# A change to a kernel

A Trainium2 kernel in Tile for eight cores. Each change is traced through the code before it is run; then its result is given, and at the end why.

## The inputs

From the reference program:

~~~python
kernel_name = 'mk_prb_d1_jaxref_r8_b8db9f'
~~~

The reference program's inputs, by name, type and shape, before any split over the cores:

~~~text
L0_attn_x: bfloat16 [4, 512, 256]
L0_attn_Wq: bfloat16 [256, 256]
L0_attn_Wk: bfloat16 [256, 16]
L0_attn_Wv: bfloat16 [256, 16]
L0_attn_Wo: bfloat16 [256, 256]
L0_attn_bo: bfloat16 [256]
L0_ffn_router_w: bfloat16 [256, 64]
L0_ffn_router_bias: bfloat16 [64]
L0_ffn_wg: bfloat16 [64, 256, 64]
L0_ffn_wu: bfloat16 [64, 256, 64]
L0_ffn_wd: bfloat16 [64, 64, 256]
L0_ffn_swg: bfloat16 [2, 256, 256]
L0_ffn_swu: bfloat16 [2, 256, 256]
L0_ffn_swd: bfloat16 [2, 256, 256]
~~~

## The kernel

This version passes the check below.

~~~python
import numpy as np
import ml_dtypes
import concourse.bass as bass
import concourse.tile as tile
from concourse import mybir
from concourse.libnrt import (
    PhysicalAddress,
    get_dma_mask_from_physical,
    logical_to_physical_core_id,
)
F32 = mybir.dt.float32
BF16 = mybir.dt.bfloat16
ALU = mybir.AluOpType
ACTF = mybir.ActivationFunctionType
AX = mybir.AxisListType
BF = ml_dtypes.bfloat16
def input_shard_spec():
    return {
        "L0_attn_x": (("core_a", "core_b"), None, None),
        "L0_attn_Wq": (None, "hbm"),
        "L0_attn_Wo": ("hbm", None),
        "L0_ffn_wg": ("hbm", None, None),
        "L0_ffn_wu": ("hbm", None, None),
        "L0_ffn_wd": ("hbm", None, None),
        "L0_ffn_swg": ("hbm", None, None),
        "L0_ffn_swu": ("hbm", None, None),
        "L0_ffn_swd": ("hbm", None, None),
    }
def _constants():
    ident = np.eye(128, dtype=np.float32)
    q = np.arange(128)[:, None] % 64
    sel = (np.arange(64)[None, :] > q).astype(np.float32)
    kk = np.arange(128)[:, None]
    j = np.arange(64)[None, :]
    mask_t = np.where((kk > j) & (kk <= j + 64), 3e38, 0.0)
    before = np.zeros((128, 64), np.float32)
    before[17::32] = -1e9
    packed = np.concatenate([ident, sel, mask_t, before], axis=1).astype(BF)
    inv = np.exp(-np.log(np.float32(10000.0)) * (np.arange(0, 8, 2, dtype=np.float32) / 8)).astype(np.float32)
    pos = np.arange(512, dtype=np.float32)
    th = (pos[:, None] * inv[None, :]).astype(np.float64)
    c, s = np.cos(th), np.sin(th)
    tab = np.concatenate([c, c, np.ones((512, 8)), -s, s], axis=1).astype(np.float32)
    tab = tab.reshape(4, 128, 24).transpose(1, 0, 2).copy()
    return packed, tab
def kernel(tc: tile.TileContext, ins: dict, outs: list) -> None:
    nc = tc.nc
    x, Wq, Wk, Wv, Wo, bo = (ins["L0_attn_" + n] for n in ("x", "Wq", "Wk", "Wv", "Wo", "bo"))
    rw, rb, wg, wu, wd, swg, swu, swd = (
        ins["L0_ffn_" + n]
        for n in ("router_w", "router_bias", "wg", "wu", "wd", "swg", "swu", "swd")
    )
    out = outs[0]
    packed_np, tab_np = _constants()
    packed_d = nc.inline_tensor(packed_np, name="packed_c")
    tab_d = nc.inline_tensor(tab_np, name="rope_c")
    with (
        tc.sbuf_pool(name="main", bufs=1) as mp,
        tc.sbuf_pool(name="ffn", bufs=3) as fp,
        tc.psum_pool(name="psf", bufs=4) as psf,
        tc.psum_pool(name="psa", bufs=4) as psa,
    ):
        def T(shape, dt, name):
            return mp.tile(shape, dt, name=name)
        xs = T([128, 4, 256], BF16, "xs")
        consts = T([128, 320], BF16, "consts")
        wqk = T([128, 2, 144], BF16, "wqk")
        def load_x(eng, h):
            eng.dma_start(
                xs[:, 2 * h : 2 * h + 2, :],
                x[0, h * 256 : h * 256 + 256].rearrange("(i p) d -> p i d", p=128),
            )
        load_x(nc.sync, 0)
        nc.scalar.dma_start(consts[:], packed_d[:])
        load_x(nc.sync, 1)
        nc.scalar.dma_start(wqk[:, :, 0:128], Wq.rearrange("(p k) c -> p k c", k=2))
        nc.gpsimd.dma_start(wqk[:, :, 128:144], Wk.rearrange("(p k) c -> p k c", k=2))
        tab = T([128, 4, 24], F32, "tab")
        nc.gpsimd.dma_start(tab[:], tab_d[:])
        ident = consts[:, 0:128]
        sel = consts[:, 128:192].bitcast(mybir.dt.uint16)
        maskt = consts[:, 192:256]
        before = consts[:, 256:320]
        wr = T([128, 2, 64], BF16, "wr")
        nc.sync.dma_start(wr[:], rw.rearrange("(p k) e -> p k e", k=2))
        wv = T([128, 2, 16], BF16, "wv")
        nc.sync.dma_start(wv[:], Wv.rearrange("(p k) c -> p k c", k=2))
        rbt = T([128, 64], BF16, "rbt")
        nc.sync.dma_start(rbt[:], rb[:].partition_broadcast(128))
        me = nc.sync.partition_id()
        mine = bass.ds((nc.vector.partition_id() % 2) * 32, 32)
        swg_s = T([128, 2, 256], BF16, "swg_s")
        swu_s = T([128, 2, 256], BF16, "swu_s")
        swd_s = T([128, 2, 256], BF16, "swd_s")
        wu_s = [T([128, 2, 16, 64], BF16, f"wu_s{a}") for a in range(2)]
        wg_s = [T([128, 2, 16, 64], BF16, f"wg_s{a}") for a in range(2)]
        wd_s = [T([128, 8, 256], BF16, f"wd_s{a}") for a in range(2)]
        wo_s = T([128, 256], BF16, "wo_s")
        bo_b = T([128, 256], BF16, "bo_b")
        nc.sync.dma_start(swu_s[:], swu[0].rearrange("(p k) h -> p k h", k=2))
        def load_up(dst, src, a):
            for k in range(2):
                nc.sync.dma_start(
                    dst[a][:, k, :, :],
                    src[a * 16 : a * 16 + 16].rearrange("e (p k) f -> k p e f", k=2)[k],
                )
        load_up(wu_s, wu, 0)
        load_up(wu_s, wu, 1)
        nc.sync.dma_start(bo_b[:], bo[:].partition_broadcast(128))
        nc.sync.dma_start(swg_s[:], swg[0].rearrange("(p k) h -> p k h", k=2))
        load_up(wg_s, wg, 0)
        load_up(wg_s, wg, 1)
        nc.sync.dma_start(wo_s[:], Wo[:, :])
        nc.sync.dma_start(swd_s[:], swd[0].rearrange("(s p) d -> p s d", p=128))
        for a in range(2):
            nc.sync.dma_start(
                wd_s[a][:],
                wd[a * 16 : a * 16 + 16].rearrange("e (fi t) d -> (e fi) t d", fi=8),
            )
        xnT = T([128, 2, 576], BF16, "xnT")
        qpad = T([128, 4, 8, 32], BF16, "qpad")
        kpad = T([128, 4, 4, 32], BF16, "kpad")
        mpad = T([128, 8, 4, 32], BF16, "mpad")
        kT = T([128, 576], BF16, "kT")
        vsb = T([128, 8, 20], BF16, "vsb")
        ones = T([128, 128], BF16, "ones")
        mhalf = T([128, 2], F32, "mhalf")
        warm = T([128, 2], F32, "warm")
        nc.gpsimd.memset(mhalf[:], -0.5)
        nc.scalar.activation(warm[:], mhalf[:], ACTF.Exp)
        nc.gpsimd.memset(ones[:], 1.0)
        nc.gpsimd.memset(xnT[:, :, 0:64], 0.0)
        nc.gpsimd.tensor_copy(kT[:, 0:64], before)
        nc.gpsimd.memset(vsb[:, :, 16:17], 1.0)
        zero = T([128, 512], BF16, "zero")
        nc.vector.memset(zero[:], 0.0)
        nc.vector.memset(mpad[:], 0.0)
        nc.vector.memset(qpad[:], 0.0)
        nc.vector.memset(qpad[:, :, :, 17:18], 1.0)
        nc.vector.memset(kpad[:], 0.0)
        ra = [T([128, 2, 9, 16], F32, f"ra{ip}") for ip in range(2)]
        rbm = [T([128, 2, 9, 16], F32, f"rbm{ip}") for ip in range(2)]
        for ip in range(2):
            nc.vector.memset(rbm[ip][:, :, :, 8:16], 0.0)
        nc.vector.memset(kpad[:, :, :, 16:17], 4.0)
        hot = psf.tile([128, 512], F32, name="hot", tag="f")
        for _ in range(5):
            nc.tensor.matmul(hot[:], zero[:, 0:128], zero[:], start=True, stop=True)
        st = T([128, 4, 6], F32, "st")
        mv = T([128, 4, 2], F32, "mv")
        rstd = T([128, 4], F32, "rstd")
        nmr = T([128, 4], F32, "nmr")
        vpe = T([128, 4], F32, "vpe")
        negm = T([128, 4], F32, "negm")
        xn = T([128, 4, 256], BF16, "xn")
        xT = T([128, 2, 512], BF16, "xT")
        plg = psa.tile([128, 448], F32, name="plg", tag="sc")
        pv = plg[:, 320:448].rearrange("p (b d) -> p b d", d=16)
        plg = plg[:, 0:320].rearrange("p (i e) -> p i e", e=64)
        wqc = T([128, 2, 144], BF16, "wqc")
        wq_h = wqc[:].rearrange("p k (h d) -> p k h d", d=16)
        tabr = T([128, 4, 24], F32, "tabr")
        cT = [T([128, 512], BF16, f"cT{a}") for a in range(2)]
        pqs_ = []
        def turn(src, dst, off, ip):
            pt = psf.tile([128, 2, 2, 128], BF16, name="ptx", tag="f")
            for ii in range(2):
                for k in range(2):
                    nc.tensor.transpose(
                        pt[:, k, ii, :],
                        src[:, ip * 2 + ii, :].rearrange("p (d k) -> p k d", k=2)[:, k, :],
                        ident,
                    )
            nc.scalar.copy(
                dst[:, :, off + ip * 256 : off + 256 + ip * 256], pt[:].rearrange("p k i t -> p k (i t)")
            )
        def proj(ip):
            pq = psa.tile([128, 2, 216], F32, name="pq", tag="sc")
            pqs_.append(pq)
            for ii in range(2):
                i = ip * 2 + ii
                for k in range(2):
                    xk = xT[:, k, i * 128 : 128 + i * 128]
                    nc.tensor.matmul(
                        pq[:, ii, 0:144], xk, wqc[:, k, :],
                        start=ii + k == 0, stop=k == 1, skip_group_check=True,
                    )
                    nc.tensor.matmul(
                        pq[:, ii, 144:216].rearrange("p (h s d) -> p h s d", s=2, d=4),
                        xk,
                        wq_h[:, k, :, 0:8].rearrange("p h (s d) -> p h s d", s=2)[:, :, ::-1, :],
                        start=False, stop=k == 1, skip_group_check=True,
                    )
            for i in (2 * ip, 2 * ip + 1):
                for k in range(2):
                    nc.tensor.matmul(
                        plg[:, i, :], xT[:, k, i * 128 : (i + 1) * 128], wr[:, k, :], start=k == 0, stop=k == 1
                    )
        def stats(h):
            hs = slice(2 * h, 2 * h + 2)
            for i in (2 * h, 2 * h + 1):
                nc.vector.bn_stats(st[:, i, :], xs[:, i, :])
            for i in (2 * h, 2 * h + 1):
                nc.vector.bn_aggr(mv[:, i, :], st[:, i, :])
            nc.vector.tensor_scalar(vpe[:, hs], mv[:, hs, 1], 1e-5, None, ALU.add)
            nc.gpsimd.tensor_tensor(rstd[:, hs], vpe[:, hs], mhalf[:], ALU.pow)
            nc.vector.tensor_scalar(negm[:, hs], mv[:, hs, 0], -1.0, None, ALU.mult)
            return nc.gpsimd.tensor_tensor(nmr[:, hs], negm[:, hs], rstd[:, hs], ALU.mult)
        def norm(i):
            nc.vector.tensor_scalar(
                xn[:, i, :], xs[:, i, :], mv[:, i, 0:1], rstd[:, i : i + 1], ALU.subtract, ALU.mult
            )
        def rope_scale(ip):
            il = slice(ip * 2, ip * 2 + 2)
            nc.vector.tensor_tensor(
                tabr[:, il, :], tab[:, il, :], rstd[:, il].unsqueeze(2).to_broadcast([128, 2, 24]), ALU.mult
            )
        def rope(ip):
            il = slice(ip * 2, ip * 2 + 2)
            pqa = pqs_[ip][:, :, 0:144].rearrange("p i (h d) -> p i h d", d=16)
            pqs = pqs_[ip][:, :, 144:216].rearrange("p i (h d) -> p i h d", d=8)
            nc.vector.tensor_tensor(
                ra[ip][:], pqa, tabr[:, il, 0:16].unsqueeze(2).to_broadcast([128, 2, 9, 16]), ALU.mult
            )
            nc.vector.tensor_tensor(
                rbm[ip][:, :, :, 0:8], pqs, tabr[:, il, 16:24].unsqueeze(2).to_broadcast([128, 2, 9, 8]), ALU.mult
            )
            nc.vector.tensor_tensor(
                kpad[:, il, :, 0:16],
                ra[ip][:, :, 8:9, :].to_broadcast([128, 2, 4, 16]),
                rbm[ip][:, :, 8:9, :].to_broadcast([128, 2, 4, 16]),
                ALU.add,
            )
            nc.vector.tensor_tensor(
                qpad[:, il, :, 0:16], ra[ip][:, :, 0:8, :], rbm[ip][:, :, 0:8, :], ALU.add
            )
        def lhs(ws, sh, t, k):
            if t < 2:
                return sh[:, k, t * 128 : (t + 1) * 128]
            a, tt = divmod(t - 2, 8)
            return ws[a][:, k, :, :].rearrange("p e (fi t) -> p (e fi) t", fi=8)[:, :, tt]
        uT = [T([128, 512], BF16, f"uT{t}") for t in range(18)]
        hT = [T([128, 512], BF16, f"hT{t}") for t in range(18)]
        def up(t, halves=(0, 1), pu=None):
            if pu is None:
                pu = psf.tile([128, 512], F32, name="pu", tag="f")
            for h in halves if t < 2 else (0,):
                cs = slice(h * 256, h * 256 + 256) if t < 2 else slice(0, 512)
                for k in range(2):
                    nc.tensor.matmul(
                        pu[:, cs], lhs(wu_s, swu_s, t, k), xnT[:, k, 64 + cs.start : 64 + cs.stop],
                        start=k == 0, stop=k == 1,
                    )
            return pu
        late = (9, 11, 13, 15, 17)
        def evac(t, pu):
            if t in late:
                nc.vector.tensor_tensor(uT[t][:], pu[:], cT[(t - 2) // 8][:], ALU.mult)
                return
            nc.scalar.copy(uT[t][:], pu[:])
            if t >= 2:
                nc.gpsimd.tensor_tensor(uT[t][:], uT[t][:], cT[(t - 2) // 8][:], ALU.mult)
        turn(xs, xT, 0, 0)
        turn(xs, xT, 0, 1)
        pcm = psa.tile([128, 144], F32, name="pcm", tag="sc")
        for k in range(2):
            nc.tensor.matmul(pcm[:], ones[:], wqk[:, k, :], start=k == 0, stop=k == 1)
        for k in range(2):
            nc.tensor.matmul(plg[:, 4, :], ones[:], wr[:, k, :], start=k == 0, stop=k == 1)
        with tc.manual_schedule(engines={mybir.EngineType.DVE, mybir.EngineType.Pool}):
            stats(0)
            pw = stats(1)
            norm(0)
            nc.scalar.activation(xn[:, 1, :], xs[:, 1, :], ACTF.Identity, bias=nmr[:, 1:2], scale=rstd[:, 1:2])
            turn(xn, xnT, 64, 0)
            nc.vector.scalar_tensor_tensor(
                wqc[:], pcm[:].unsqueeze(1).to_broadcast([128, 2, 144]), -1.0 / 256.0, wqk[:], ALU.mult, ALU.add
            )
            rope_scale(0)
            norm(2)
            norm(3)
            rope_scale(1)
            proj(0)
            rope(0)
            turn(xn, xnT, 64, 1)
            proj(1)
            rope(1)
            pus = [up(t, (0,)) for t in range(2)]
            for t in range(2):
                up(t, (1,), pus[t])
        lgs = T([128, 5, 64], F32, "lgs")
        nc.scalar.copy(lgs[:], plg)
        for b in range(8):
            for k in range(2):
                nc.tensor.matmul(
                    pv[:, b, :], xnT[:, k, b * 64 : b * 64 + 128], wv[:, k, :], start=k == 0, stop=k == 1
                )
        nc.scalar.copy(vsb[:, :, 0:16], pv)
        qT1 = [T([128, 4, 128], BF16, f"qT1{h}") for h in range(2)]
        qT2 = [T([128, 4, 128], BF16, f"qT2{h}") for h in range(2)]
        def qh(i, j):
            return qpad[:, i, 4 * j : 4 * j + 4, :].rearrange("p h d -> p (h d)")
        def turn_q(hf):
            pt = psa.tile([128, 6, 128], BF16, name="ptq", tag="sc")
            for ii in range(2):
                nc.tensor.transpose(
                    pt[:, 4 + ii, :], kpad[:, hf * 2 + ii, :, :].rearrange("p r d -> p (r d)"), ident
                )
            for ii in range(2):
                for j in range(2):
                    nc.tensor.transpose(
                        pt[:, 2 * ii : 2 * ii + 2, j * 64 : j * 64 + 64], qh(hf * 2 + ii, j), ident
                    )
            nc.scalar.mul(
                kT[:, 64 + hf * 256 : 320 + hf * 256], pt[:, 4:6, :].rearrange("p i t -> p (i t)"), 0.25
            )
            nc.scalar.copy(qT1[hf][:], pt[:, 0:4, :])
        turn_q(0)
        for t in range(2):
            evac(t, pus[t])
        turn_q(1)
        S4 = [128, 4, 64]
        lg = T(S4, F32, "lg")
        lb = T(S4, F32, "lb")
        m8 = T([128, 4, 8], F32, "m8")
        nlmax = T([128, 4], F32, "nlmax")
        ex = T(S4, F32, "ex")
        den = T([128, 4], F32, "den")
        cdup = T([128, 4, 2, 16, 8], BF16, "cdup")
        nc.gpsimd.tensor_tensor(
            lb[:], lgs[:, 4:5, :].to_broadcast(S4), nmr[:].unsqueeze(2).to_broadcast(S4), ALU.mult
        )
        nc.gpsimd.tensor_tensor(lg[:], lgs[:, 0:4, :], rstd[:].unsqueeze(2).to_broadcast(S4), ALU.mult)
        nc.gpsimd.tensor_tensor(lg[:], lg[:], lb[:], ALU.add)
        nc.gpsimd.tensor_tensor(lb[:], lg[:], rbt[:].unsqueeze(1).to_broadcast(S4), ALU.add)
        def router_top():
            nc.vector.tensor_reduce(nlmax[:], lg[:], axis=AX.X, op=ALU.max, negate=True)
            for i in range(4):
                nc.vector.max(m8[:, i, :], lb[:, i, :])
            for i in range(4):
                nc.scalar.activation(ex[:, i, :], lg[:, i, :], ACTF.Exp, bias=nlmax[:, i : i + 1])
        def router_weights():
            for i in range(4):
                nc.vector.scalar_tensor_tensor(
                    ex[:, i, :], lb[:, i, :], m8[:, i, 3:4], ex[:, i, :], ALU.is_ge, ALU.mult,
                    accum_out=den[:, i : i + 1],
                )
            nc.vector.reciprocal(den[:], den[:])
            for i in range(4):
                dst = cdup[:, i, :, :, :].rearrange("p a e f -> p (a e) f")
                src = ex[:, i, mine].unsqueeze(2).to_broadcast([128, 32, 8])
                nc.vector.tensor_scalar(dst, src, den[:, i : i + 1], None, ALU.mult)
        def router_transpose(a):
            pt = psa.tile([128, 512], BF16, name="ptc", tag="sc")
            for i in range(4):
                nc.tensor.transpose(
                    pt[:, i * 128 : (i + 1) * 128],
                    cdup[:, i, a, :, :].rearrange("p e f -> p (e f)"),
                    ident,
                )
            nc.scalar.copy(cT[a][:], pt[:])
        PT = [T([128, 4, 4, 128], BF16, f"PT{hf}") for hf in range(2)]
        asb = T([128, 8, 4, 16], BF16, "asb")
        aT = T([128, 512], BF16, "aT")
        def score_max(hf):
            for gp in (0, 2):
                ps = [psa.tile([128, 4, 128], F32, name="ps", tag="sc") for _ in range(2)]
                for bi in range(4):
                    b = hf * 4 + bi
                    for g in (gp, gp + 1):
                        nc.tensor.matmul(
                            ps[g - gp][:, bi, :],
                            qT1[hf][32 * g : 32 * g + 32, bi, :],
                            kT[32 * g : 32 * g + 32, b * 64 : b * 64 + 128],
                            start=True, stop=True,
                        )
                for g in (gp, gp + 1):
                    nc.vector.copy_predicated(
                        ps[g - gp][:, :, 64:128],
                        sel.unsqueeze(1).to_broadcast([128, 4, 64]),
                        ps[g - gp][:, :, 0:64],
                    )
                    nc.vector.tensor_reduce(
                        mpad[:, hf * 4 : hf * 4 + 4, g, 16], ps[g - gp][:, :, 64:128],
                        axis=AX.X, op=ALU.max, negate=True,
                    )
        def fold_max(hf):
            pt = psa.tile([128, 4, 2, 64], F32, name="ptm", tag="sc")
            for ii in range(2):
                for j in range(2):
                    nc.tensor.matmul(
                        pt[:, 2 * ii : 2 * ii + 2, j, :], qh(hf * 2 + ii, j), ident,
                        start=ii + j == 0, stop=False, skip_group_check=True,
                    )
            for bi in range(4):
                nc.tensor.matmul(
                    pt[:, bi, :, :],
                    mpad[:, hf * 4 + bi, :, :].rearrange("p g d -> p (g d)"),
                    ident, start=False, stop=True, skip_group_check=True,
                )
            nc.scalar.copy(qT2[hf][:], pt[:].rearrange("p b j q -> p b (j q)"))
        def probs(hf):
            for gp in (0, 2):
                ps = [psa.tile([128, 4, 128], F32, name="pst", tag="sc") for _ in range(2)]
                for bi in range(4):
                    b = hf * 4 + bi
                    for g in (gp, gp + 1):
                        nc.tensor.matmul(
                            ps[g - gp][:, bi, :],
                            kT[32 * g : 32 * g + 32, b * 64 : b * 64 + 128],
                            qT2[hf][32 * g : 32 * g + 32, bi, :],
                            start=True, stop=True,
                        )
                for g in (gp, gp + 1):
                    last = nc.scalar.activation(PT[hf][:, g, :, :], ps[g - gp][:], ACTF.Exp)
                pr = PT[hf][:, g - 1 : g + 1, :, :].rearrange("p g b (j q) -> p (g b j) q", j=2)
                nc.vector.tensor_tensor(
                    pr, pr, maskt.unsqueeze(1).to_broadcast([128, 16, 64]), ALU.min
                )
            return last
        def attend(hf):
            po = psa.tile([128, 4, 4, 17], F32, name="po", tag="sc")
            for bi in range(4):
                b = hf * 4 + bi
                for g in range(4):
                    nc.tensor.matmul(
                        po[:, bi, g, :], PT[hf][:, g, bi, :], vsb[:, b, 0:17], start=True, stop=True
                    )
            rec = T([128, 4, 4], F32, f"rec{hf}")
            nc.vector.reciprocal(rec[:], po[:, :, :, 16])
            nc.vector.tensor_tensor(
                asb[:, hf * 4 : hf * 4 + 4, :, :],
                po[:, :, :, 0:16],
                rec[:].unsqueeze(3).to_broadcast([128, 4, 4, 16]),
                ALU.mult,
            )
            pa = psa.tile([128, 4, 64], F32, name="pa", tag="sc")
            for bi in range(4):
                for j in range(2):
                    nc.tensor.matmul(
                        pa[64 * j : 64 * j + 64, bi, :],
                        asb[:, hf * 4 + bi, :, :].rearrange("p g d -> p (g d)"),
                        ident[:, 64 * j : 64 * j + 64],
                        start=True, stop=True,
                    )
            nc.scalar.copy(aT[:, hf * 256 : hf * 256 + 256], pa[:].rearrange("p b q -> p (b q)"))
        score_max(0)
        router_top()
        fold_max(0)
        score_max(1)
        router_weights()
        router_transpose(0)
        router_transpose(1)
        probs(0)
        fold_max(1)
        last_exp = probs(1)
        xh = T([128, 4, 256], F32, "xh")
        boh = T([128, 256], F32, "boh")
        recv = [T([128, 8, 256], BF16, f"recv{i}") for i in range(4)]
        with tc.issue_after(pw.ins):
            nc.gpsimd.tensor_scalar(boh[:], bo_b[:], 0.5, None, ALU.mult)
            for i in range(4):
                nc.gpsimd.tensor_scalar(xh[:, i, :], xs[:, i, :], 0.5, None, ALU.mult)
                nc.gpsimd.tensor_tensor(xh[:, i, :], xh[:, i, :], boh[:], ALU.add)
            for i in range(4):
                nc.gpsimd.memset(recv[i][:, :, :].bitcast(F32), 0.0)
        for t in range(2, 18):
            if t not in late:
                evac(t, up(t))
        outv = out.rearrange("c (i p) d -> i p c d", p=128)
        recv = [recv0[:] for recv0 in recv]
        pieces = [(0, 0, 256), (1, 0, 256), (2, 0, 256), (3, 0, 128), (3, 128, 256)]
        with tc.collective(
            replica_groups=[list(range(8))],
            shared_outs=recv,
            sems=5,
        ) as cc:
            pos = {}
            def down(n, t):
                i, lo, hi = pieces[n]
                if t == 0:
                    pos[n] = psa.tile([128, 256], F32, name=f"pout{n}", tag="sc")
                w = swd_s[:, t, lo:hi] if t < 2 else wd_s[(t - 2) // 8][:, (t - 2) % 8, lo:hi]
                nc.tensor.matmul(
                    pos[n][:, lo:hi], hT[t][:, i * 128 : i * 128 + 128], w, start=t == 0, stop=False
                )
            def project(n):
                i, lo, hi = pieces[n]
                nc.tensor.matmul(
                    pos[n][:, lo:hi], aT[:, i * 128 : i * 128 + 128], wo_s[:, lo:hi], start=False, stop=True
                )
                nc.vector.tensor_tensor(recv[i][:, 0, lo:hi], pos[n][:, lo:hi], xh[:, i, lo:hi], ALU.add)
            def exchange(first, ns):
                for arm in tc.SwitchCoreId([mybir.EngineType.Pool], n=128):
                    rank = arm.logical % 8
                    if rank == 0:
                        if first:
                            cc.wait_entry_barrier(synchronizes=[recv[3][:, 1:8, :]])
                        inc = 0
                        for r in range(1, 8):
                            src = logical_to_physical_core_id(arm.logical + r, arm.node_id_4)
                            inc += bin(get_dma_mask_from_physical(src, arm.pa.phys)).count("1")
                        for n in ns:
                            i, lo, hi = pieces[n]
                            cc.wait_inc(cc.sems[n], inc, acquire=[recv[i][:, 1:8, lo:hi]])
                    else:
                        dst = logical_to_physical_core_id(arm.logical - rank, arm.node_id_4)
                        pa = PhysicalAddress.from_phys(dst, node_id=arm.node_id_4)
                        for n in ns:
                            i, lo, hi = pieces[n]
                            cc.remote_dma(
                                recv[i][:, rank, lo:hi],
                                recv[i][:, 0, lo:hi],
                                remote_sem=cc.sems[n],
                                pid=pa.pnc,
                                routing_id=pa.rid,
                                dma_engine_mask=get_dma_mask_from_physical(arm.pa.phys, dst),
                            )
            def finish(n):
                i, lo, hi = pieces[n]
                fin = T([128, 4, hi - lo], BF16, f"fin{n}")
                r2 = recv[i].rearrange("p (c s) d -> p c s d", s=2)
                nc.vector.tensor_tensor(fin[:], r2[:, :, 0, lo:hi], r2[:, :, 1, lo:hi], ALU.add)
                with tc.If(me == 0):
                    nc.sync.dma_start(outv[i][:, :, lo:hi], fin[:])
            with tc.issue_after(last_exp.ins):
                for t in range(18):
                    pg = psf.tile([128, 512], F32, name="pg", tag="f")
                    for k in range(2):
                        nc.tensor.matmul(
                            pg[:], lhs(wg_s, swg_s, t, k), xnT[:, k, 64:576], start=k == 0, stop=k == 1
                        )
                    sg = fp.tile([128, 512], BF16, name="sg", tag="sg")
                    nc.scalar.activation(sg[:], pg[:], ACTF.Silu)
                    nc.vector.tensor_tensor(hT[t][:], sg[:], uT[t][:], ALU.mult)
                    if t in (1, 3):
                        attend(t // 2)
                    if t + 5 in late:
                        evac(t + 5, up(t + 5))
                    if t >= 2:
                        down(0, t - 2)
            down(0, 16)
            down(0, 17)
            with tc.manual_schedule(engines={mybir.EngineType.DVE, mybir.EngineType.Pool}):
                for n in range(5):
                    if n:
                        for t in range(18):
                            down(n, t)
                    project(n)
                    if n == 1:
                        exchange(True, (0, 1))
                    if n == 2:
                        finish(0)
                    if n == 3:
                        finish(1)
                exchange(False, (2, 3, 4))
                for n in (2, 3, 4):
                    finish(n)
~~~

## The check

Each version is built for the chip and then run in the instruction-level simulator with its race detector on. The run must end, and the outputs must be finite and agree with the reference within bounds. A version can fail by a data race, a semaphore race, a deadlock, NaN or inf, wrong values, a read of memory that it has not written, or a refusal by the build. The simulator fills memory that was never written with NaN and refuses most reads of bytes that still belong to an earlier tile. Tile gives a tile its slot at its first write; tiles of one tag take their slots in the order in which the code first writes them, while other ready work may be reordered; a deadlock over slots is found when the kernel is built. The race detector takes semaphore waits and drains, with what follows from them, as order. Queue order serves between TensorE's matmuls and transposes, except in the row-tile case below; on another engine it does not order a compute instruction's write after an earlier compute instruction's read, whatever the distance. It also counts as data races, when nothing orders them, two engines on one PSUM bank and 32-partition quadrant, reads included; two matmuls from different row tiles of one tiling mode into one bank and quadrant; and two Pool instructions in which different Q7 cores both read or both write the same 16 partitions, the cores being counted from each operand's start partition. A wait on an engine's compute instruction covers its earlier compute instructions. Most reads of SBUF or PSUM bytes last written under another tensor's name are refused, padding included.

## Change 1, to the kernel above

~~~diff
--- before.py
+++ after.py
@@ -1,3 +1,4 @@
+from contextlib import ExitStack
 import numpy as np
 import ml_dtypes
 import concourse.bass as bass
@@ -55,6 +56,7 @@
     packed_d = nc.inline_tensor(packed_np, name="packed_c")
     tab_d = nc.inline_tensor(tab_np, name="rope_c")
     with (
+        ExitStack() as ctx,
         tc.sbuf_pool(name="main", bufs=1) as mp,
         tc.sbuf_pool(name="ffn", bufs=3) as fp,
         tc.psum_pool(name="psf", bufs=4) as psf,
@@ -62,6 +64,11 @@
     ):
         def T(shape, dt, name):
             return mp.tile(shape, dt, name=name)
+        E = mybir.EngineType
+        ctx.enter_context(tc.manual_schedule(engines={E.PE, E.Activation, E.DVE, E.Pool}))
+        mine = bass.ds((nc.vector.partition_id() % 2) * 32, 32)
+        zero = T([128, 128], BF16, "zero")
+        nc.gpsimd.memset(zero[:], 0.0)
         xs = T([128, 4, 256], BF16, "xs")
         consts = T([128, 320], BF16, "consts")
         wqk = T([128, 2, 144], BF16, "wqk")
@@ -88,7 +95,6 @@
         rbt = T([128, 64], BF16, "rbt")
         nc.sync.dma_start(rbt[:], rb[:].partition_broadcast(128))
         me = nc.sync.partition_id()
-        mine = bass.ds((nc.vector.partition_id() % 2) * 32, 32)
         swg_s = T([128, 2, 256], BF16, "swg_s")
         swu_s = T([128, 2, 256], BF16, "swu_s")
         swd_s = T([128, 2, 256], BF16, "swd_s")
@@ -126,26 +132,26 @@
         ones = T([128, 128], BF16, "ones")
         mhalf = T([128, 2], F32, "mhalf")
         warm = T([128, 2], F32, "warm")
+        ra = [T([128, 2, 9, 16], F32, f"ra{ip}") for ip in range(2)]
+        rbm = [T([128, 2, 9, 16], F32, f"rbm{ip}") for ip in range(2)]
         nc.gpsimd.memset(mhalf[:], -0.5)
         nc.scalar.activation(warm[:], mhalf[:], ACTF.Exp)
         nc.gpsimd.memset(ones[:], 1.0)
         nc.gpsimd.memset(xnT[:, :, 0:64], 0.0)
+        nc.gpsimd.memset(vsb[:, :, 16:17], 1.0)
+        nc.gpsimd.memset(qpad[:].bitcast(F32), 0.0)
+        nc.gpsimd.memset(qpad[:, :, :, 17:18], 1.0)
+        for ip in range(2):
+            nc.gpsimd.memset(rbm[ip][:, :, :, 8:16], 0.0)
         nc.gpsimd.tensor_copy(kT[:, 0:64], before)
-        nc.gpsimd.memset(vsb[:, :, 16:17], 1.0)
-        zero = T([128, 512], BF16, "zero")
-        nc.vector.memset(zero[:], 0.0)
         nc.vector.memset(mpad[:], 0.0)
-        nc.vector.memset(qpad[:], 0.0)
-        nc.vector.memset(qpad[:, :, :, 17:18], 1.0)
         nc.vector.memset(kpad[:], 0.0)
-        ra = [T([128, 2, 9, 16], F32, f"ra{ip}") for ip in range(2)]
-        rbm = [T([128, 2, 9, 16], F32, f"rbm{ip}") for ip in range(2)]
-        for ip in range(2):
-            nc.vector.memset(rbm[ip][:, :, :, 8:16], 0.0)
         nc.vector.memset(kpad[:, :, :, 16:17], 4.0)
-        hot = psf.tile([128, 512], F32, name="hot", tag="f")
+        hot = psf.tile([128, 4, 128], F32, name="hot", tag="f")
         for _ in range(5):
-            nc.tensor.matmul(hot[:], zero[:, 0:128], zero[:], start=True, stop=True)
+            nc.tensor.matmul(
+                hot[:], zero[:], zero[:].unsqueeze(1).to_broadcast([128, 4, 128]), start=True, stop=True
+            )
         st = T([128, 4, 6], F32, "st")
         mv = T([128, 4, 2], F32, "mv")
         rstd = T([128, 4], F32, "rstd")
@@ -154,6 +160,7 @@
         negm = T([128, 4], F32, "negm")
         xn = T([128, 4, 256], BF16, "xn")
         xT = T([128, 2, 512], BF16, "xT")
+        pcm = psa.tile([128, 144], F32, name="pcm", tag="sc")
         plg = psa.tile([128, 448], F32, name="plg", tag="sc")
         pv = plg[:, 320:448].rearrange("p (b d) -> p b d", d=16)
         plg = plg[:, 0:320].rearrange("p (i e) -> p i e", e=64)
@@ -191,11 +198,6 @@
                         wq_h[:, k, :, 0:8].rearrange("p h (s d) -> p h s d", s=2)[:, :, ::-1, :],
                         start=False, stop=k == 1, skip_group_check=True,
                     )
-            for i in (2 * ip, 2 * ip + 1):
-                for k in range(2):
-                    nc.tensor.matmul(
-                        plg[:, i, :], xT[:, k, i * 128 : (i + 1) * 128], wr[:, k, :], start=k == 0, stop=k == 1
-                    )
         def stats(h):
             hs = slice(2 * h, 2 * h + 2)
             for i in (2 * h, 2 * h + 1):
@@ -252,7 +254,7 @@
                         start=k == 0, stop=k == 1,
                     )
             return pu
-        late = (9, 11, 13, 15, 17)
+        late = (7, 9, 11, 13, 15, 16, 17)
         def evac(t, pu):
             if t in late:
                 nc.vector.tensor_tensor(uT[t][:], pu[:], cT[(t - 2) // 8][:], ALU.mult)
@@ -261,47 +263,43 @@
             if t >= 2:
                 nc.gpsimd.tensor_tensor(uT[t][:], uT[t][:], cT[(t - 2) // 8][:], ALU.mult)
         turn(xs, xT, 0, 0)
+        stats(0)
         turn(xs, xT, 0, 1)
-        pcm = psa.tile([128, 144], F32, name="pcm", tag="sc")
         for k in range(2):
             nc.tensor.matmul(pcm[:], ones[:], wqk[:, k, :], start=k == 0, stop=k == 1)
         for k in range(2):
             nc.tensor.matmul(plg[:, 4, :], ones[:], wr[:, k, :], start=k == 0, stop=k == 1)
-        with tc.manual_schedule(engines={mybir.EngineType.DVE, mybir.EngineType.Pool}):
-            stats(0)
-            pw = stats(1)
-            norm(0)
-            nc.scalar.activation(xn[:, 1, :], xs[:, 1, :], ACTF.Identity, bias=nmr[:, 1:2], scale=rstd[:, 1:2])
-            turn(xn, xnT, 64, 0)
-            nc.vector.scalar_tensor_tensor(
-                wqc[:], pcm[:].unsqueeze(1).to_broadcast([128, 2, 144]), -1.0 / 256.0, wqk[:], ALU.mult, ALU.add
-            )
-            rope_scale(0)
-            norm(2)
-            norm(3)
-            rope_scale(1)
-            proj(0)
-            rope(0)
-            turn(xn, xnT, 64, 1)
-            proj(1)
-            rope(1)
-            pus = [up(t, (0,)) for t in range(2)]
-            for t in range(2):
-                up(t, (1,), pus[t])
+        for i in range(4):
+            for k in range(2):
+                nc.tensor.matmul(
+                    plg[:, i, :], xT[:, k, i * 128 : (i + 1) * 128], wr[:, k, :], start=k == 0, stop=k == 1
+                )
+        stats(1)
+        norm(0)
+        nc.scalar.activation(xn[:, 1, :], xs[:, 1, :], ACTF.Identity, bias=nmr[:, 1:2], scale=rstd[:, 1:2])
         lgs = T([128, 5, 64], F32, "lgs")
         nc.scalar.copy(lgs[:], plg)
-        for b in range(8):
-            for k in range(2):
-                nc.tensor.matmul(
-                    pv[:, b, :], xnT[:, k, b * 64 : b * 64 + 128], wv[:, k, :], start=k == 0, stop=k == 1
-                )
-        nc.scalar.copy(vsb[:, :, 0:16], pv)
+        turn(xn, xnT, 64, 0)
+        nc.vector.scalar_tensor_tensor(
+            wqc[:], pcm[:].unsqueeze(1).to_broadcast([128, 2, 144]), -1.0 / 256.0, wqk[:], ALU.mult, ALU.add
+        )
+        rope_scale(0)
+        norm(2)
+        norm(3)
+        rope_scale(1)
+        proj(0)
+        turn(xn, xnT, 64, 1)
+        proj(1)
+        rope(0)
+        rope(1)
+        pus = [up(t, (0,)) for t in range(2)]
         qT1 = [T([128, 4, 128], BF16, f"qT1{h}") for h in range(2)]
         qT2 = [T([128, 4, 128], BF16, f"qT2{h}") for h in range(2)]
         def qh(i, j):
             return qpad[:, i, 4 * j : 4 * j + 4, :].rearrange("p h d -> p (h d)")
         def turn_q(hf):
-            pt = psa.tile([128, 6, 128], BF16, name="ptq", tag="sc")
+            pool, tag = ((psa, "sc"), (psf, "f"))[hf]
+            pt = pool.tile([128, 6, 128], BF16, name="ptq", tag=tag)
             for ii in range(2):
                 nc.tensor.transpose(
                     pt[:, 4 + ii, :], kpad[:, hf * 2 + ii, :, :].rearrange("p r d -> p (r d)"), ident
@@ -315,10 +313,6 @@
                 kT[:, 64 + hf * 256 : 320 + hf * 256], pt[:, 4:6, :].rearrange("p i t -> p (i t)"), 0.25
             )
             nc.scalar.copy(qT1[hf][:], pt[:, 0:4, :])
-        turn_q(0)
-        for t in range(2):
-            evac(t, pus[t])
-        turn_q(1)
         S4 = [128, 4, 64]
         lg = T(S4, F32, "lg")
         lb = T(S4, F32, "lb")
@@ -333,12 +327,14 @@
         nc.gpsimd.tensor_tensor(lg[:], lgs[:, 0:4, :], rstd[:].unsqueeze(2).to_broadcast(S4), ALU.mult)
         nc.gpsimd.tensor_tensor(lg[:], lg[:], lb[:], ALU.add)
         nc.gpsimd.tensor_tensor(lb[:], lg[:], rbt[:].unsqueeze(1).to_broadcast(S4), ALU.add)
+        def router_max():
+            nc.vector.tensor_reduce(nlmax[:], lg[:], axis=AX.X, op=ALU.max, negate=True)
+        def router_exp():
+            for i in range(4):
+                nc.scalar.activation(ex[:, i, :], lg[:, i, :], ACTF.Exp, bias=nlmax[:, i : i + 1])
         def router_top():
-            nc.vector.tensor_reduce(nlmax[:], lg[:], axis=AX.X, op=ALU.max, negate=True)
             for i in range(4):
                 nc.vector.max(m8[:, i, :], lb[:, i, :])
-            for i in range(4):
-                nc.scalar.activation(ex[:, i, :], lg[:, i, :], ACTF.Exp, bias=nlmax[:, i : i + 1])
         def router_weights():
             for i in range(4):
                 nc.vector.scalar_tensor_tensor(
@@ -351,7 +347,7 @@
                 src = ex[:, i, mine].unsqueeze(2).to_broadcast([128, 32, 8])
                 nc.vector.tensor_scalar(dst, src, den[:, i : i + 1], None, ALU.mult)
         def router_transpose(a):
-            pt = psa.tile([128, 512], BF16, name="ptc", tag="sc")
+            pt = psf.tile([128, 512], BF16, name="ptc", tag="f")
             for i in range(4):
                 nc.tensor.transpose(
                     pt[:, i * 128 : (i + 1) * 128],
@@ -362,30 +358,29 @@
         PT = [T([128, 4, 4, 128], BF16, f"PT{hf}") for hf in range(2)]
         asb = T([128, 8, 4, 16], BF16, "asb")
         aT = T([128, 512], BF16, "aT")
-        def score_max(hf):
-            for gp in (0, 2):
-                ps = [psa.tile([128, 4, 128], F32, name="ps", tag="sc") for _ in range(2)]
-                for bi in range(4):
-                    b = hf * 4 + bi
-                    for g in (gp, gp + 1):
-                        nc.tensor.matmul(
-                            ps[g - gp][:, bi, :],
-                            qT1[hf][32 * g : 32 * g + 32, bi, :],
-                            kT[32 * g : 32 * g + 32, b * 64 : b * 64 + 128],
-                            start=True, stop=True,
-                        )
+        def score_max(hf, gp):
+            ps = [psa.tile([128, 4, 128], F32, name="ps", tag="sc") for _ in range(2)]
+            for bi in range(4):
+                b = hf * 4 + bi
                 for g in (gp, gp + 1):
-                    nc.vector.copy_predicated(
-                        ps[g - gp][:, :, 64:128],
-                        sel.unsqueeze(1).to_broadcast([128, 4, 64]),
-                        ps[g - gp][:, :, 0:64],
-                    )
-                    nc.vector.tensor_reduce(
-                        mpad[:, hf * 4 : hf * 4 + 4, g, 16], ps[g - gp][:, :, 64:128],
-                        axis=AX.X, op=ALU.max, negate=True,
-                    )
+                    nc.tensor.matmul(
+                        ps[g - gp][:, bi, :],
+                        qT1[hf][32 * g : 32 * g + 32, bi, :],
+                        kT[32 * g : 32 * g + 32, b * 64 : b * 64 + 128],
+                        start=True, stop=True,
+                    )
+            for g in (gp, gp + 1):
+                nc.vector.copy_predicated(
+                    ps[g - gp][:, :, 64:128],
+                    sel.unsqueeze(1).to_broadcast([128, 4, 64]),
+                    ps[g - gp][:, :, 0:64],
+                )
+                nc.vector.tensor_reduce(
+                    mpad[:, hf * 4 : hf * 4 + 4, g, 16], ps[g - gp][:, :, 64:128],
+                    axis=AX.X, op=ALU.max, negate=True,
+                )
         def fold_max(hf):
-            pt = psa.tile([128, 4, 2, 64], F32, name="ptm", tag="sc")
+            pt = psf.tile([128, 4, 2, 64], F32, name="ptm", tag="f")
             for ii in range(2):
                 for j in range(2):
                     nc.tensor.matmul(
@@ -399,33 +394,36 @@
                     ident, start=False, stop=True, skip_group_check=True,
                 )
             nc.scalar.copy(qT2[hf][:], pt[:].rearrange("p b j q -> p b (j q)"))
-        def probs(hf):
-            for gp in (0, 2):
-                ps = [psa.tile([128, 4, 128], F32, name="pst", tag="sc") for _ in range(2)]
-                for bi in range(4):
-                    b = hf * 4 + bi
-                    for g in (gp, gp + 1):
-                        nc.tensor.matmul(
-                            ps[g - gp][:, bi, :],
-                            kT[32 * g : 32 * g + 32, b * 64 : b * 64 + 128],
-                            qT2[hf][32 * g : 32 * g + 32, bi, :],
-                            start=True, stop=True,
-                        )
+        def probs(hf, gp):
+            ps = [psa.tile([128, 4, 128], F32, name="pst", tag="sc") for _ in range(2)]
+            for bi in range(4):
+                b = hf * 4 + bi
                 for g in (gp, gp + 1):
-                    last = nc.scalar.activation(PT[hf][:, g, :, :], ps[g - gp][:], ACTF.Exp)
-                pr = PT[hf][:, g - 1 : g + 1, :, :].rearrange("p g b (j q) -> p (g b j) q", j=2)
-                nc.vector.tensor_tensor(
-                    pr, pr, maskt.unsqueeze(1).to_broadcast([128, 16, 64]), ALU.min
-                )
+                    nc.tensor.matmul(
+                        ps[g - gp][:, bi, :],
+                        kT[32 * g : 32 * g + 32, b * 64 : b * 64 + 128],
+                        qT2[hf][32 * g : 32 * g + 32, bi, :],
+                        start=True, stop=True,
+                    )
+            for g in (gp, gp + 1):
+                last = nc.scalar.activation(PT[hf][:, g, :, :], ps[g - gp][:], ACTF.Exp)
             return last
+        def window(hf, gp):
+            pr = PT[hf][:, gp : gp + 2, :, :].rearrange("p g b (j q) -> p (g b j) q", j=2)
+            nc.vector.tensor_tensor(
+                pr, pr, maskt.unsqueeze(1).to_broadcast([128, 16, 64]), ALU.min
+            )
+        po_ = [None, None]
         def attend(hf):
-            po = psa.tile([128, 4, 4, 17], F32, name="po", tag="sc")
+            po = po_[hf] = psa.tile([128, 4, 4, 17], F32, name="po", tag="sc")
             for bi in range(4):
                 b = hf * 4 + bi
                 for g in range(4):
                     nc.tensor.matmul(
                         po[:, bi, g, :], PT[hf][:, g, bi, :], vsb[:, b, 0:17], start=True, stop=True
                     )
+        def attend_norm(hf):
+            po = po_[hf]
             rec = T([128, 4, 4], F32, f"rec{hf}")
             nc.vector.reciprocal(rec[:], po[:, :, :, 16])
             nc.vector.tensor_tensor(
@@ -434,6 +432,7 @@
                 rec[:].unsqueeze(3).to_broadcast([128, 4, 4, 16]),
                 ALU.mult,
             )
+        def attend_turn(hf):
             pa = psa.tile([128, 4, 64], F32, name="pa", tag="sc")
             for bi in range(4):
                 for j in range(2):
@@ -444,29 +443,62 @@
                         start=True, stop=True,
                     )
             nc.scalar.copy(aT[:, hf * 256 : hf * 256 + 256], pa[:].rearrange("p b q -> p (b q)"))
-        score_max(0)
+        pool_work = T([128, 4, 256], F32, "xh")
+        xh = pool_work
+        boh = T([128, 256], F32, "boh")
+        recv = [T([128, 8, 256], BF16, f"recv{i}") for i in range(4)]
+        def residual(i):
+            nc.gpsimd.tensor_scalar(xh[:, i, :], xs[:, i, :], 0.5, None, ALU.mult)
+            nc.gpsimd.tensor_tensor(xh[:, i, :], xh[:, i, :], boh[:], ALU.add)
+        for i in range(4):
+            nc.gpsimd.memset(recv[i][:, :, :].bitcast(F32), 0.0)
+        nc.gpsimd.tensor_scalar(boh[:], bo_b[:], 0.5, None, ALU.mult)
+        residual(0)
+        residual(1)
+        turn_q(0)
+        for t in range(2):
+            up(t, (1,), pus[t])
+        for b in range(8):
+            for k in range(2):
+                nc.tensor.matmul(
+                    pv[:, b, :], xnT[:, k, b * 64 : b * 64 + 128], wv[:, k, :], start=k == 0, stop=k == 1
+                )
+        nc.scalar.copy(vsb[:, :, 0:16], pv)
+        evac(0, pus[0])
+        evac(1, pus[1])
+        router_max()
+        score_max(0, 0)
+        turn_q(1)
+        router_exp()
+        score_max(0, 2)
         router_top()
+        def ups(*ts):
+            for t in ts:
+                evac(t, up(t))
+        ups(2, 3, 4)
         fold_max(0)
-        score_max(1)
+        ups(5)
+        probs(0, 0)
         router_weights()
+        ups(6)
+        probs(0, 2)
+        score_max(1, 0)
         router_transpose(0)
         router_transpose(1)
-        probs(0)
+        score_max(1, 2)
+        ups(8, 10, 12)
+        window(0, 0)
+        window(0, 2)
         fold_max(1)
-        last_exp = probs(1)
-        xh = T([128, 4, 256], F32, "xh")
-        boh = T([128, 256], F32, "boh")
-        recv = [T([128, 8, 256], BF16, f"recv{i}") for i in range(4)]
-        with tc.issue_after(pw.ins):
-            nc.gpsimd.tensor_scalar(boh[:], bo_b[:], 0.5, None, ALU.mult)
-            for i in range(4):
-                nc.gpsimd.tensor_scalar(xh[:, i, :], xs[:, i, :], 0.5, None, ALU.mult)
-                nc.gpsimd.tensor_tensor(xh[:, i, :], xh[:, i, :], boh[:], ALU.add)
-            for i in range(4):
-                nc.gpsimd.memset(recv[i][:, :, :].bitcast(F32), 0.0)
-        for t in range(2, 18):
-            if t not in late:
-                evac(t, up(t))
+        ups(14)
+        probs(1, 0)
+        probs(1, 2)
+        attend(0)
+        attend_norm(0)
+        residual(2)
+        residual(3)
+        window(1, 0)
+        window(1, 2)
         outv = out.rearrange("c (i p) d -> i p c d", p=128)
         recv = [recv0[:] for recv0 in recv]
         pieces = [(0, 0, 256), (1, 0, 256), (2, 0, 256), (3, 0, 128), (3, 128, 256)]
@@ -523,36 +555,51 @@
                 nc.vector.tensor_tensor(fin[:], r2[:, :, 0, lo:hi], r2[:, :, 1, lo:hi], ALU.add)
                 with tc.If(me == 0):
                     nc.sync.dma_start(outv[i][:, :, lo:hi], fin[:])
-            with tc.issue_after(last_exp.ins):
-                for t in range(18):
-                    pg = psf.tile([128, 512], F32, name="pg", tag="f")
-                    for k in range(2):
-                        nc.tensor.matmul(
-                            pg[:], lhs(wg_s, swg_s, t, k), xnT[:, k, 64:576], start=k == 0, stop=k == 1
-                        )
-                    sg = fp.tile([128, 512], BF16, name="sg", tag="sg")
-                    nc.scalar.activation(sg[:], pg[:], ACTF.Silu)
-                    nc.vector.tensor_tensor(hT[t][:], sg[:], uT[t][:], ALU.mult)
-                    if t in (1, 3):
-                        attend(t // 2)
-                    if t + 5 in late:
-                        evac(t + 5, up(t + 5))
-                    if t >= 2:
-                        down(0, t - 2)
-            down(0, 16)
-            down(0, 17)
-            with tc.manual_schedule(engines={mybir.EngineType.DVE, mybir.EngineType.Pool}):
-                for n in range(5):
-                    if n:
-                        for t in range(18):
-                            down(n, t)
-                    project(n)
-                    if n == 1:
-                        exchange(True, (0, 1))
-                    if n == 2:
-                        finish(0)
-                    if n == 3:
-                        finish(1)
-                exchange(False, (2, 3, 4))
-                for n in (2, 3, 4):
-                    finish(n)
+            pgs = {}
+            def gate(t):
+                pgs[t] = psf.tile([128, 512], F32, name="pg", tag="f")
+                for k in range(2):
+                    nc.tensor.matmul(
+                        pgs[t][:], lhs(wg_s, swg_s, t, k), xnT[:, k, 64:576], start=k == 0, stop=k == 1
+                    )
+            def hidden(t):
+                sg = fp.tile([128, 512], BF16, name="sg", tag="sg")
+                nc.scalar.activation(sg[:], pgs[t][:], ACTF.Silu)
+                nc.vector.tensor_tensor(hT[t][:], sg[:], uT[t][:], ALU.mult)
+            extra = {4: 7, 6: 9, 8: 11, 10: 13, 12: 15, 13: 16, 14: 17}
+            for t in range(22):
+                if t < 18:
+                    gate(t)
+                if t == 3:
+                    attend_turn(0)
+                if t == 4:
+                    attend(1)
+                    attend_norm(1)
+                if t in extra:
+                    evac(extra[t], up(extra[t]))
+                if t == 5:
+                    attend_turn(1)
+                if t >= 3 and t - 3 < 18:
+                    hidden(t - 3)
+                if t >= 5 and t < 18:
+                    down(0, t - 5)
+            for t in range(13):
+                down(1, t)
+            for t in range(13, 18):
+                down(0, t)
+            for t in range(13, 18):
+                down(1, t)
+            for n in range(5):
+                if n > 1:
+                    for t in range(18):
+                        down(n, t)
+                project(n)
+                if n == 1:
+                    exchange(True, (0, 1))
+                if n == 2:
+                    finish(0)
+                if n == 3:
+                    finish(1)
+            exchange(False, (2, 3, 4))
+            for n in (2, 3, 4):
+                finish(n)
~~~

### Trace

1. The hunks, in diff order.
 - An `ExitStack` enters `manual_schedule` for PE, Activation, DVE and Pool over the whole kernel; `mine` moves up; `zero` shrinks to [128,128] with a Pool memset.
 - The memsets of `qpad` and `rbm` go from DVE to Pool; `hot` uses a broadcast moving operand.
 - `pcm` is declared before `plg`; the router matmuls leave `proj`.
 - `late` becomes (7, 9, 11, 13, 15, 16, 17).
 - Stats, norm, turn, proj and rope are written out in order; `pv` moves after `turn_q(0)`.
 - `turn_q(1)`, `ptc` and `ptm` move to tag "f".
 - `router_top` is split in three; `score_max` and `probs` take `gp`; `window`, `attend_norm` and `attend_turn` are split off.
 - Residual and `recv` memsets move up; `ups(...)` calls are spread between attention and router steps.
 - The gate loop becomes a pipeline with `gate(t)`, `hidden(t-3)`, `extra` and `down(0, t-5)`.

2. `zero[:].unsqueeze(1).to_broadcast([128, 4, 128])` gives 512 moving columns, and `hot` [128,4,128] F32 is 2048 bytes, one bank. Pool writes `zero` before the first matmul reads it. This closes.

3. Pool memset `qpad[:].bitcast(F32)`: the last dim of 32 BF16 becomes 16 F32 in SBUF, which Pool may write. The following `qpad[:, :, :, 17:18]` memset starts at partition 0 too, so each core keeps its own 16 partitions. DVE's `rope` writes columns 0:16 later under a tracked dependency. `rbm[ip][:, :, :, 8:16]` is written by Pool before `rope` reads it. No fault here.

4. Could `plg` lose its sums through the new order? Matmuls write slot 4 (k=0, 1), then slots 0 to 3, each group closed before the next `start`. The PSUM page of the Trainium skill says `first_mm` clears bits, not data, so closed sums survive. `nc.scalar.copy(lgs[:], plg)` precedes the `pv` matmuls in the code, and the tracked bank dependency orders them. Closed by that.

5. Slots of "sc" (4). First writes: `pcm`, `plg`, `pq` 0, `pq` 1. Then `ptq` 0 takes what `pcm` gives up after the `wqc` instruction. `plg` ends at the copy into `vsb`, before `score_max(0, 0)` takes two. `score_max` and `probs` end their pairs inside the call. `po` ends at `attend_norm`, and `pa` at its copy. From t=5 `pos[0]` holds one, then `pos[1]`; later ones come as `project` ends earlier ones. At most four are live.

6. Slots of "f" (4). `hot` and four `ptx` pass through; two `pu` wait until `evac(0)` and `evac(1)`, while only `ptx`-like short tiles are around. In the gate loop at t=4, after `gate(4)`, `pgs` 1, 2, 3 and 4 are live and `up(7)` wants a fifth. Does that lock? `pgs[1]` is freed by ACT's Silu in `hidden(1)`. Between `hidden(0)` and `hidden(1)` ACT has nothing that depends on `up(7)`, because 7 is in `late` and its evacuation is on DVE. `sg` has 3 buffers, so `sg` 1 is free. PE waits, ACT frees, PE goes on.
 At t=6, `up(9)` waits for Silu 3, whose `sg` slot was freed by `hidden(0)`'s DVE multiply at t=3. At t=14, `up(17)` waits for Silu 11, which needs `sg` 8 multiplied at t=11. Every such chain is finite.

7. Who writes `uT` before `hidden`? `extra` gives uT 7 at t=4 against `hidden(7)` at t=10; uT 16 at t=13 against t=19; uT 17 at t=14 against t=20. The non-late ones are 0 and 1, from `evac(0, pus[0])` and `evac(1, pus[1])`, and 2, 3, 4, 5, 6, 8, 10, 12 and 14, called through `ups`. The set of 18 is complete.

8. `down(0, t-5)` runs t=5 to 17, giving 0 to 12, then 13 to 17 after the loop. `hidden(t-3)` precedes `down(0, t-5)` in each trip, so `hT` 0 to 12 exist. `down(1, 0..12)` follows, then 13 to 17 for both. `project(1)` reads `aT` 128:256, written at t=3. Counts agree.

9. `evac` has moved earlier, so what does it read? For a `t` not in `late` the unchanged tail is `nc.scalar.copy(uT[t][:], pu[:])` and `nc.gpsimd.tensor_tensor(uT[t][:], uT[t][:], cT[(t - 2) // 8][:], ALU.mult)`. For t = 2, 3, 4, 5 and 6 the index is 0, so the Pool multiply reads `cT[0]`, all 512 columns.
 The only writer of `cT[0]` is `nc.scalar.copy(cT[a][:], pt[:])` in `router_transpose(0)`.
 The new order is `router_top()`, `ups(2, 3, 4)`, `fold_max(0)`, `ups(5)`, `probs(0, 0)`, `router_weights()`, `ups(6)`, `probs(0, 2)`, `score_max(1, 0)`, `router_transpose(0)`.
 So five reads of `cT[0]` are recorded before its first write. In the old order the loop `for t in range(2, 18)` stood after both `router_transpose` calls.

10. Can something still put the write first? Dependencies follow the order in which instructions are traced: a read with no earlier writer has nothing to wait for, and the later copy becomes a write after a read, ordered behind it. Manual scheduling also keeps Pool in code order. There is no memset of `cT`, and `T` only declares it. The read of 2 at `ups(2, 3, 4)` therefore meets bytes with no value under that name. The multiply would give NaN in `uT[2]` if the read were let through, and then in `hT[2]` and the outputs. Since the tile takes its slot at its first write, an earlier stop in the build over the unplaced tile is possible too.

11. The remaining moved reads. `router_exp` follows `router_max`, and `router_weights` follows both it and `router_top`. `fold_max(0)` reads `mpad`, fully cleared by DVE. `kT` for `score_max(0, ...)` reaches column 320, written by `turn_q(0)` and the Pool copy. `ups(8)` (index 0) and `ups(10, 12)` with `ups(14)` (index 1) come after both transposes. `attend(0)` follows both windows of half 0. `recv` memsets keep the order 0 to 3 ahead of the collective. Nothing else is read early.

12. Weighing: slots, accumulation groups and indices hold. The reads of `cT[0]` by the evacuations of tiles 2 to 6 precede its only writer on every schedule, since the order is fixed by the code. The expected failure is a read of memory that was never written; a stop over the missing slot, or NaN, is the lesser alternative.

Verdict before the run: it reads memory that it has not written, or goes out of bounds (chance of passing: 3 in 100).

### Result

The version read memory that it had not written, or went out of bounds.

~~~text
concourse.bass_interp.WorkerFailure: Worker process crashed during simulation: 1 (exit code 1), 2 (exit code 1), 3 (exit code 1), 4 (exit code 1), 5 (exit code 1), 6 (exit code 1), 7 (exit code 1), 8 (exit code 1)
Worker 1 raised RuntimeError: Attempt to read data for sbuf tensor cT0_200 (id: 48) accessed memory that's uninitialized
(The other workers' errors are in this exception's `raised`, and on stderr.)
~~~

## Trying a fix

Step 9 found this fault: the message's `cT0_200`, on Worker 1, is `cT[0]`, read by the Pool multiplies of tiles 2 to 6 before `router_transpose(0)`. A repair can defer those five multiplies; the ACT copies that empty PSUM may stay early.

~~~diff
--- before.py
+++ after.py
@@ -261,5 +261,6 @@
                 return
             nc.scalar.copy(uT[t][:], pu[:])
-            if t >= 2:
+        def weigh(*ts):
+            for t in ts:
                 nc.gpsimd.tensor_tensor(uT[t][:], uT[t][:], cT[(t - 2) // 8][:], ALU.mult)
         turn(xs, xT, 0, 0)
@@ -485,11 +486,14 @@
         score_max(1, 0)
         router_transpose(0)
+        weigh(2, 3, 4, 5, 6)
         router_transpose(1)
         score_max(1, 2)
         ups(8, 10, 12)
+        weigh(8, 10, 12)
         window(0, 0)
         window(0, 2)
         fold_max(1)
         ups(14)
+        weigh(14)
         probs(1, 0)
         probs(1, 2)
~~~

All nine Pool multiplies now follow the copy that writes their `cT` tile, once each and before the gate loop reads `uT`. The PSUM copies keep their places, so no slot moves, and no SBUF is added. The failing version was built and reached simulation, which speaks against a slot deadlock. A race or early read behind the first stop, most likely around the collective, is the remaining risk. Chance of passing: 86 in 100.

The patched version passed the check.

The run confirms that the whole patch closes the fault in the simulator; it was not run on a chip. The patch cures it: the same multiplies run after the write they need, and the early ACT copies and the spread `ups` calls stay. It gives up only the early Pool multiplies of tiles 2 to 6. The calls for 8, 10, 12 and 14 restore what the `evac` hunk removed; no hunk was tested alone.

## Why change 1 failed

The deciding rule is the check's: most reads of memory that was never written are refused, a Pool multiply's read of its operand among them. Dependencies follow code order, so a read placed before a tile's only writer has nothing to wait for, and the writer is ordered behind it. Before the change, the loop `for t in range(2, 18)` stood after both `router_transpose` calls, which protected these lines.

A chip would be harmed too: by the code, tiles 2 to 6 would be multiplied by whatever SBUF held, not by the router weights (not run).

The trace in hindsight. The trace's forecast was right. Step 9 decided it, by listing the calls in code order against the only writer of `cT[0]`; step 10 added that no dependency could put the write first.

Step 6 has a count worth a second look: "`pgs` 1, 2, 3 and 4 are live and `up(7)` wants a fifth". `hidden(0)` runs at t=3 and `hidden(1)` only later in trip t=4, so the count holds against the code.

Step 11's "`ups(8)` (index 0) and `ups(10, 12)` with `ups(14)` (index 1)" also holds: 6 // 8 = 0, 8 // 8 = 1 and 12 // 8 = 1.

The first result settles step 10's doubt between a stop in the build and a refused read: the build went through and the simulator refused the read. The patched version passed, so no second failure of the check lay behind the first.

To carry over. When a reordering calls a helper earlier, list every tile the helper reads, including ones indexed inside it such as `cT[(t - 2) // 8]`, and find each one's first writer in the new code order.
